# A change to a kernel

A Trainium2 kernel in Tile for eight cores. Each change is traced through the code before it is run; then its result is given, and at the end why.

## The inputs

From the reference program:

~~~python
kernel_name = 'mk_macaron_d1_jaxref_r4_a3cb0b'
~~~

The reference program's inputs, by name, type and shape, before any split over the cores:

~~~text
L0_attn_x: bfloat16 [2, 2048, 256]
L0_attn_Wq: bfloat16 [256, 256]
L0_attn_bq: bfloat16 [256]
L0_attn_Wk: bfloat16 [256, 1024]
L0_attn_bk: bfloat16 [1024]
L0_attn_Wv: bfloat16 [256, 1024]
L0_attn_bv: bfloat16 [1024]
L0_attn_Wo: bfloat16 [1024, 256]
L0_attn_bo: bfloat16 [256]
L0_attn_Wc: bfloat16 [16, 64]
L0_ffn_W_r: bfloat16 [256, 256]
L0_ffn_W_k: bfloat16 [256, 256]
L0_ffn_W_v: bfloat16 [256, 256]
L0_ffn_mu_r: bfloat16 [256]
L0_ffn_mu_k: bfloat16 [256]
~~~

## The kernel

This version passes the check below.

~~~python
import numpy as np
from concourse import bass, mybir
bf16 = mybir.dt.bfloat16
f32 = mybir.dt.float32
AF = mybir.ActivationFunctionType
OP = mybir.AluOpType
ALL = ("core_a", "core_b", "hbm")
G8 = [list(range(8))]
EPS = 1e-5
def input_shard_spec():
    return {
        "L0_attn_x": ("core_a", None, None),
        "L0_attn_Wq": (None, ALL),
        "L0_attn_bq": (ALL,),
        "L0_attn_Wk": (None, ALL),
        "L0_attn_bk": (ALL,),
        "L0_attn_Wv": (None, ALL),
    }
def _select_table():
    t = np.zeros((8, 32, 8), np.float32)
    for c in range(8):
        b, r = divmod(c, 4)
        for i in range(4):
            k = 4 * i + r - 1
            if k >= 0:
                t[c, k, i] = 1.0
                t[c, 8 * (k // 4) + 4 * b + k % 4, 4 + i] = 1.0
    return t
def kernel(tc, ins, outs):
    nc = tc.nc
    x = ins["L0_attn_x"]
    W = {k: ins["L0_ffn_W_" + k] for k in "rkv"}
    table = nc.inline_tensor(_select_table(), name="halo_select")
    from contextlib import ExitStack
    with ExitStack() as es:
        cst = es.enter_context(tc.sbuf_pool(name="cst", bufs=1))
        sm = es.enter_context(tc.sbuf_pool(name="sm", bufs=8))
        wk = es.enter_context(tc.sbuf_pool(name="wk", bufs=4))
        pp = es.enter_context(tc.sbuf_pool(name="pp", bufs=4))
        ps_o = es.enter_context(tc.psum_pool(name="ps_o", bufs=2))
        es_x = es.enter_context(ExitStack())
        ps_x = es_x.enter_context(tc.psum_pool(name="ps_x", bufs=5))
        es.enter_context(tc.manual_schedule())
        def const(shape, dt, name):
            return cst.tile(shape, dt, name=name)
        wld = {k: const([128, 2, 256], bf16, "wld_" + k) for k in "rkv"}
        xb = const([128, 4, 256], bf16, "xb")
        xh = const([16, 256], bf16, "xh")
        sel32 = const([32, 8], f32, "sel32")
        mu = const([128, 2, 2], bf16, "mu")
        wq = const([128, 2, 32], bf16, "wq")
        wc = const([32, 128], bf16, "wc")
        bq = const([32, 1], bf16, "bq")
        bk = const([128, 1], bf16, "bk")
        wkk = const([128, 2, 128], bf16, "wkk")
        wv = const([128, 2, 128], bf16, "wv")
        wo = const([128, 8, 256], bf16, "wo")
        bv = const([128, 8], bf16, "bv")
        bo = const([128, 256], bf16, "bo")
        xa = [const([128, 8, 256], bf16, f"xa{i}") for i in range(4)]
        yr = [const([128, 8, 128], bf16, f"yr{i}") for i in range(4)]
        og = [const([128, 8, 256], bf16, f"og{i}") for i in range(4)]
        hal = const([32, 256], bf16, "hal")
        V = [[const([128, 4, 2, 65], bf16, f"v{b}{i}") for i in range(4)] for b in range(2)]
        ident = const([128, 128], bf16, "ident")
        mhalf = const([128, 4], f32, "mhalf")
        dummy = const([128, 1], f32, "dummy")
        wz = const([128, 512], bf16, "wz")
        nc.vector.memset(wz[:], 0.0)
        nc.vector.memset(ident[:], 1.0)
        nc.vector.memset(mhalf[:], -0.5)
        nc.scalar.dma_start(out=mu[:, 1, :], in_=ins["L0_ffn_mu_k"].rearrange("(a p) -> p a", p=128))
        nc.scalar.dma_start(out=wld["k"][:], in_=W["k"].rearrange("(a p) c -> p a c", p=128))
        nc.scalar.dma_start(out=xh[:], in_=x[0].rearrange("(k p) f -> k p f", p=128)[:, 127, :])
        pid = nc.sync.partition_id()
        rr = nc.sync.snap(pid % 4) if hasattr(nc.sync, "snap") else pid % 4
        xv = x[0].rearrange("(i q p) f -> q p i f", i=4, q=4, p=128)
        nc.sync.dma_start(out=xb[:, 0, :], in_=xv[bass.ds(rr, 1), :, 0, :].rearrange("o p f -> (o p) f"))
        nc.sync.dma_start(out=sel32[:], in_=table[bass.ds(pid, 1), :, :].rearrange("o p f -> (o p) f"))
        nc.scalar.dma_start(out=mu[:, 0, :], in_=ins["L0_ffn_mu_r"].rearrange("(a p) -> p a", p=128))
        nc.scalar.dma_start(out=wld["r"][:], in_=W["r"].rearrange("(a p) c -> p a c", p=128))
        nc.scalar.dma_start(out=wld["v"][:], in_=W["v"].rearrange("(a p) c -> p a c", p=128))
        nc.sync.dma_start(out=xb[:, 1:4, :], in_=xv[bass.ds(rr, 1), :, 1:4, :].rearrange("o p i f -> (o p) i f"))
        warm_t = ps_x.tile([128, 512], f32, tag="warm", bufs=1, name="warm")
        def warm(n, cols=512):
            for _ in range(n):
                nc.tensor.matmul(warm_t[:, 0:cols], lhsT=wz[:, 0:128], rhs=wz[:, 0:cols], start=True, stop=True,
                                 skip_group_check=True)
        warm(8)
        nc.gpsimd.affine_select(out=ident[:], in_=ident[:], pattern=[[-1, 128]], compare_op=OP.is_equal,
                                fill=0.0, base=0, channel_multiplier=1)
        nc.gpsimd.memset(wc[:], 0.0)
        nc.scalar.activation(dummy[:], mhalf[:, 0:1], AF.Exp)
        nc.sync.dma_start(out=wq[:], in_=ins["L0_attn_Wq"].rearrange("(a p) c -> p a c", p=128))
        nc.sync.dma_start(out=wc[0:16, 0:64], in_=ins["L0_attn_Wc"][:, :])
        nc.sync.dma_start(out=wc[16:32, 64:128], in_=ins["L0_attn_Wc"][:, :])
        nc.sync.dma_start(out=bq[:], in_=ins["L0_attn_bq"].rearrange("(p o) -> p o", o=1))
        nc.sync.dma_start(out=bk[:], in_=ins["L0_attn_bk"].rearrange("(p o) -> p o", o=1))
        nc.sync.dma_start(out=wkk[:], in_=ins["L0_attn_Wk"].rearrange("(a p) c -> p a c", p=128))
        nc.sync.dma_start(out=wv[:], in_=ins["L0_attn_Wv"].rearrange("(a p) c -> p a c", p=128))
        nc.sync.dma_start(out=wo[:], in_=ins["L0_attn_Wo"].rearrange("(a p) c -> p a c", p=128))
        nc.sync.dma_start(out=bv[:], in_=ins["L0_attn_bv"].rearrange("(a p) -> p a", p=128))
        nc.sync.dma_start(out=bo[:], in_=ins["L0_attn_bo"][:].partition_broadcast(128))
        cc = es.enter_context(tc.collective(
            replica_groups=G8, sems=16,
            shared_outs=[t[:] for t in xa + yr + og] + [hal[:]]))
        sems = list(cc.sems)
        def bcast(dst, src, **kw):
            s = sems.pop(0)
            inc = cc.remote_dma_broadcast_einops(dst, src, remote_sem=s, **kw)
            cc.wait_inc(s, inc, acquire=[dst])
        x_open = [True]
        early = [True]
        def psum(shape, dt, name):
            if x_open[0]:
                return ps_x.tile(shape, dt, tag="x", name=name)
            return ps_o.tile(shape, dt, tag="o", name=name)
        def copy_out(dst, src):
            if early[0]:
                nc.scalar.copy(dst, src)
            else:
                nc.vector.tensor_copy(dst, src)
        def ln_stats(src, n):
            st = sm.tile([n, 6], f32, name="st", tag="st")
            nc.vector.bn_stats(st[:], src)
            mv = sm.tile([n, 2], f32, name="mv", tag="mv")
            nc.vector.bn_aggr(mv[:], st[:])
            ve = sm.tile([n, 1], f32, name="ve", tag="ve")
            nc.vector.tensor_scalar(ve[:], mv[:, 1:2], EPS, None, op0=OP.add)
            rs = sm.tile([n, 1], f32, name="rs", tag="rs")
            if early[0]:
                nc.gpsimd.tensor_tensor(rs[:], ve[:], mhalf[:n, 0:1], op=OP.pow)
            return mv, rs, ve
        def ln_pow(st, n):
            if not early[0]:
                nc.gpsimd.tensor_tensor(st[1][:], st[2][:], mhalf[:n, 0:1], op=OP.pow)
        def ln_apply(src, dst, st):
            nc.vector.tensor_scalar(dst, src, st[0][:, 0:1], st[1][:], op0=OP.subtract, op1=OP.mult)
        def transposed(src):
            pt = psum([128, 2, 128], bf16, "ptx")
            for ct in range(2):
                nc.tensor.transpose(pt[:, ct, :], src[:, ct * 128:(ct + 1) * 128], ident[:])
            return pt
        wT = {}
        def ffn(xt, resid, out, halo=None):
            pk = psum([128, 2, 128], f32, "pk")
            for s in range(2):
                if s == 1 and halo is not None:
                    halo()
                for jt in range(2):
                    for ct in range(2):
                        nc.tensor.matmul(pk[:, jt, :], lhsT=wT["k"][s][:, ct, jt * 128:(jt + 1) * 128],
                                         rhs=xt[:, ct, 1 - s:129 - s], start=(s == 0 and jt == 0 and ct == 0),
                                         stop=(s == 1 and ct == 1), skip_group_check=True)
            rk = wk.tile([128, 2, 128], bf16, name="rk", tag="rk")
            if early[0]:
                nc.scalar.activation(rk[:], pk[:], AF.Relu)
            else:
                nc.vector.tensor_scalar(rk[:], pk[:], 0.0, None, op0=OP.max)
            pr = psum([128, 256], f32, "pr")
            n = 0
            for s in range(2):
                for ct in range(2):
                    nc.tensor.matmul(pr[:], lhsT=xt[:, ct, 1 - s:129 - s], rhs=wT["r"][s][:, ct, :],
                                     start=(n == 0), stop=(n == 3))
                    n += 1
            if early[0]:
                yield 0.8
            k2 = wk.tile([128, 2, 128], bf16, name="k2", tag="k2")
            nc.vector.tensor_tensor(k2[:], rk[:], rk[:], op=OP.mult)
            th = wk.tile([128, 256], f32, name="th", tag="th")
            nc.scalar.activation(th[:], pr[:], AF.Tanh, scale=0.5)
            if not early[0]:
                yield 0.8
            pv = psum([128, 256], f32, "pv")
            for jt in range(2):
                nc.tensor.matmul(pv[:], lhsT=k2[:, jt, :], rhs=wT["v"][:, jt, :], start=(jt == 0), stop=(jt == 1))
            if early[0]:
                yield 0.3
            u = wk.tile([128, 256], f32, name="u", tag="u")
            nc.vector.scalar_tensor_tensor(u[:], th[:], 1.0, pv[:], op0=OP.add, op1=OP.mult)
            nc.vector.tensor_tensor(out, u[:], resid, op=OP.add)
        xnh = const([16, 256], bf16, "xnh")
        xt1 = [const([128, 2, 129], bf16, f"xt1_{i}") for i in range(4)]
        x1 = [const([128, 256], f32, f"x1_{i}") for i in range(4)]
        phs = const([128, 2, 4], bf16, "phs")
        def stage1(i):
            st = ln_stats(xb[:, i, :], 128)
            yield 0
            assert early[0]
            xn = wk.tile([128, 256], bf16, name="xn", tag="xn")
            ln_apply(xb[:, i, :], xn[:], st)
            pt = transposed(xn)
            if early[0]:
                yield 0.1
            copy_out(xt1[i][:, :, 1:129], pt[:])
            nc.gpsimd.tensor_copy(xt1[i][:, :, 0:1], phs[:, :, i:i + 1])
            yield 0
            yield from ffn(xt1[i], xb[:, i, :], x1[i][:])
            st = ln_stats(x1[i][:], 128)
            yield 0
            if not early[0]:
                ln_pow(st, 128)
                yield 0
            xn2 = wk.tile([128, 256], bf16, name="xn2", tag="xn")
            ln_apply(x1[i][:], xn2[:], st)
            pt = transposed(xn2)
            if early[0]:
                yield 0.1
            xs = wk.tile([128, 2, 128], bf16, name="xs", tag="xs")
            copy_out(xs[:], pt[:])
            if not early[0]:
                yield 0
            bcast(xa[i][:], xs[:].rearrange("p a t -> p (a t)"), repeat="R p f -> S p R f")
        sel = const([32, 8], bf16, "sel")
        muf = const([128, 2, 2], f32, "muf")
        omu = const([128, 2, 2], f32, "omu")
        wT["v"] = const([128, 2, 256], bf16, "wvT")
        for k in "kr":
            wT[k] = (const([128, 2, 256], bf16, f"w{k}T1"), const([128, 2, 256], bf16, f"w{k}T2"))
        def weight_t(k):
            pt = ps_x.tile([128, 2, 256], bf16, tag="x", name="pt")
            for ct in range(2):
                for dt_ in range(2):
                    nc.tensor.transpose(pt[:, ct, dt_ * 128:(dt_ + 1) * 128],
                                        wld[k][:, dt_, ct * 128:(ct + 1) * 128], ident[:])
            return pt
        s1 = [stage1(i) for i in range(4)]
        sth = ln_stats(xh[:], 16)
        nc.vector.tensor_copy(muf[:, 1, :], mu[:, 1, :])
        nc.vector.tensor_scalar(omu[:, 1, :], mu[:, 1, :], -1.0, 1.0, op0=OP.mult, op1=OP.add)
        ptk = weight_t("k")
        for s, m_ in ((0, muf), (1, omu)):
            for ct in range(2):
                nc.scalar.activation(wT["k"][s][:, ct, :], ptk[:, ct, :], AF.Copy, scale=m_[:, 1, ct:ct + 1])
        warm(1)
        next(s1[0])
        ln_apply(xh[:], xnh[:], sth)
        nc.vector.tensor_copy(sel[:], sel32[:])
        nc.vector.tensor_copy(muf[:, 0, :], mu[:, 0, :])
        nc.vector.tensor_scalar(omu[:, 0, :], mu[:, 0, :], -1.0, 1.0, op0=OP.mult, op1=OP.add)
        ptr = weight_t("r")
        for ct in range(2):
            nc.scalar.activation(wT["r"][1][:, ct, :], ptr[:, ct, :], AF.Copy, scale=omu[:, 0, ct:ct + 1])
        ph = ps_x.tile([128, 2, 4], f32, tag="x", name="ph")
        for ct in range(2):
            nc.tensor.matmul(ph[:, ct, :], lhsT=xnh[:, ct * 128:(ct + 1) * 128], rhs=sel[0:16, 0:4],
                             start=True, stop=True)
        next(s1[0])
        nc.vector.tensor_copy(phs[:], ph[:])
        ptv = weight_t("v")
        next(s1[0])
        warm(2, 256)
        nc.vector.tensor_tensor(wT["r"][0][:], ptr[:], muf[:, 0, :].unsqueeze(2).to_broadcast([128, 2, 256]), op=OP.mult)
        nc.scalar.mul(wT["v"][:], ptv[:], 0.25)
        next(s1[1])
        next(s1[0])
        next(s1[0])
        next(s1[1])
        next(s1[1])
        wqT = const([32, 2, 128], bf16, "wqT")
        wqc = const([128, 2, 128], bf16, "wqc")
        bqc = const([128, 1], f32, "bqc")
        bkf = const([128, 1], f32, "bkf")
        bvb = const([128, 8, 128], bf16, "bvb")
        bias_o = const([128, 256], f32, "bias_o")
        x1b = [const([128, 256], f32, f"x1b_{i}") for i in range(4)]
        def prep_q():
            pq = psum([32, 2, 128], bf16, "pq")
            for ct in range(2):
                nc.tensor.transpose(pq[:, ct, :], wq[:, ct, :], ident[:])
            nc.scalar.copy(wqT[:], pq[:])
            yield
            pw = psum([128, 2, 128], f32, "pw")
            for ct in range(2):
                nc.tensor.matmul(pw[:, ct, :], lhsT=wqT[:, ct, :], rhs=wc[:], start=True, stop=True)
            nc.scalar.copy(wqc[:], pw[:])
            pb = psum([128, 1], f32, "pb")
            nc.tensor.matmul(pb[:], lhsT=wc[:], rhs=bq[:], start=True, stop=True)
            nc.scalar.copy(bqc[:], pb[:])
            nc.scalar.copy(bkf[:], bk[:])
        def prep_bias():
            nc.gpsimd.tensor_copy(bvb[:], bv[:].unsqueeze(2).to_broadcast([128, 8, 128]))
            yield 0
            yield 0
            pbo = psum([128, 256], f32, "pbo")
            for kt in range(8):
                nc.tensor.matmul(pbo[:], lhsT=bvb[:, kt, :], rhs=wo[:, kt, :], start=(kt == 0), stop=(kt == 7))
            nc.vector.tensor_tensor(bias_o[:], pbo[:], bo[:], op=OP.add)
            yield 1.0
        qT = [[const([128, 512], bf16, f"qT{b}{i}") for i in range(4)] for b in range(2)]
        kT = [[const([128, 512], bf16, f"kT{b}{i}") for i in range(4)] for b in range(2)]
        Y = [const([128, 8, 128], bf16, f"Y{i}") for i in range(4)]
        rec = const([128, 2, 8, 4], f32, "rec")
        def project(b, i):
            xv_ = xa[i][:].rearrange("p r (a t) -> p a r t", a=2)
            for w_, bias_, dst in ((wqc, bqc, qT[b][i]), (wkk, bkf, kT[b][i])):
                p_ = psum([128, 512], f32, "pqk")
                for ct in range(2):
                    nc.tensor.matmul(p_[:], lhsT=w_[:, ct, :], rhs=xv_[:, ct, 4 * b:4 * b + 4, :],
                                     start=(ct == 0), stop=(ct == 1))
                if early[0] and w_ is wkk:
                    nc.scalar.activation(dst[:], p_[:], AF.Identity, bias=bias_[:])
                else:
                    nc.vector.tensor_scalar(dst[:], p_[:], bias_[:], None, op0=OP.add)
            yield 1.06
            p_ = psum([128, 4, 128], f32, "pvv")
            for q in range(4):
                for ct in range(2):
                    nc.tensor.matmul(p_[:, q, :], lhsT=xv_[:, ct, 4 * b + q, :], rhs=wv[:, ct, :],
                                     start=(ct == 0), stop=(ct == 1))
            nc.vector.tensor_copy(V[b][i][:, :, :, 0:64], p_[:].rearrange("p q (h l) -> p q h l", h=2))
            yield 0.53
        def finalize(i):
            tail = i == 3
            nc.gpsimd.tensor_tensor(x1b[i][:], x1[i][:], bias_o[:], op=OP.add)
            yield 0
            pt = psum([128, 8, 128], bf16, "pty")
            for kt in range(8):
                nc.tensor.transpose(pt[:, kt, :], yr[i][:, kt, :], ident[:])
            yT = wk.tile([128, 8, 128], bf16, name="yT", tag="yT")
            nc.vector.tensor_copy(yT[:], pt[:])
            yield 0.55
            po = psum([128, 256], f32, "po")
            for kt in range(8):
                nc.tensor.matmul(po[:], lhsT=yT[:, kt, :], rhs=wo[:, kt, :], start=(kt == 0), stop=(kt == 7))
            x2 = wk.tile([128, 256], f32, name="x2", tag="x2")
            nc.vector.tensor_tensor(x2[:], po[:], x1b[i][:], op=OP.add)
            st = ln_stats(x2[:], 128)
            yield 1.05
            ln_pow(st, 128)
            yield 0
            xn3 = wk.tile([128, 256], bf16, name="xn3", tag="xn3")
            ln_apply(x2[:], xn3[:], st)
            pt = transposed(xn3)
            xt = wk.tile([128, 2, 129], bf16, name="xt3", tag="xt3")
            copy_out(xt[:, :, 1:129], pt[:])
            yield 0.1
            bcast(hal[8 * i:8 * i + 8, :], xn3[127:128, :], repeat="R p f -> S (R p) f")
            yield 0
            yield 0
            def halo():
                ph = psum([128, 2, 1], f32, "ph3")
                n = 8 * (i + 1)
                for ct in range(2):
                    nc.tensor.matmul(ph[:, ct, :], lhsT=hal[0:n, ct * 128:(ct + 1) * 128],
                                     rhs=sel[0:n, 4 + i:5 + i], start=True, stop=True)
                nc.vector.tensor_copy(xt[:, :, 0:1], ph[:])
            ob = wk.tile([128, 256], bf16, name="ob", tag="ob")
            if not tail:
                halo()
                yield 0.05
            yield from ffn(xt, x2[:], ob[:], halo=halo if tail else None)
            yield 0
            bcast(og[i][:], ob[:], repeat="R p f -> S p R f")
            for b in range(2):
                nc.sync.dma_start(out=outs[0][b, 512 * i:512 * i + 512, :].rearrange("(r p) f -> p r f", p=128),
                                  in_=og[i][:, 4 * b:4 * b + 4, :])
        steps = [(b, g, p) for g in range(8) for b in range(2) for p in range(g + 1)]
        S_t, P_t, acc_t = {}, {}, {}
        def qk(t):
            b, g, p = steps[t]
            S = S_t[t] = ps_s.tile([128, 2, 512], f32, tag="S", name="S")
            for kt in range(2):
                d = 128 if (p == g and kt == 1) else 0
                ki, kq = divmod(2 * p + kt, 4)
                for h in range(2):
                    hs = slice(64 * h, 64 * h + 64)
                    nc.tensor.matmul(S[:, h, 256 * kt:256 * kt + 256 - d],
                                     lhsT=kT[b][ki][hs, kq * 128:(kq + 1) * 128],
                                     rhs=qT[b][g // 2][hs, 256 * (g % 2) + d:256 * (g % 2) + 256],
                                     start=True, stop=True)
        def softexp(t):
            b, g, p = steps[t]
            S = S_t.pop(t)
            P = P_t[t] = pp.tile([128, 2, 512], bf16, tag="P", name="P")
            n = 384 if p == g else 512
            nc.scalar.activation(P[:, :, 0:n], S[:, :, 0:n], AF.Exp, scale=0.125)
            if p == g:
                for kt in range(2):
                    nc.gpsimd.affine_select(out=P[:, :, 256 * kt:256 * kt + 128], in_=P[:, :, 256 * kt:256 * kt + 128],
                                            pattern=[[0, 2], [1, 128]], compare_op=OP.is_ge, fill=0.0,
                                            base=0, channel_multiplier=-1)
        def av(t):
            b, g, p = steps[t]
            P = P_t.pop(t)
            if p == 0:
                acc_t[(b, g)] = [ps_a.tile([128, 2, 2, 65], f32, tag=f"acc{z}", name=f"acc{z}") for z in range(2)]
            acc = acc_t[(b, g)]
            for kt in range(2):
                ki, kq = divmod(2 * p + kt, 4)
                for h in range(2):
                    for qb in range(2):
                        if p == g and kt == 1 and qb == 0:
                            continue
                        col = 256 * kt + 128 * qb - (128 if p == g and kt == 1 else 0)
                        for z in range(2):
                            zs = slice(64 * z, 64 * z + 64)
                            nc.tensor.matmul(acc[z][:, h, qb, :], lhsT=P[zs, h, col:col + 128],
                                             rhs=V[b][ki][zs, kq, h, :],
                                             start=(p == 0 and kt == 0 and h == 0 and qb == 0),
                                             stop=(p == g and kt == qb), skip_group_check=True)
            if p == g:
                lo = wk.tile([128, 2, 2, 65], f32, name="lo", tag="lo")
                nc.vector.tensor_copy(lo[:], acc[0][:])
                u = wk.tile([128, 2, 2, 65], f32, name="su", tag="su")
                nc.vector.tensor_tensor(u[:], lo[:], acc[1][:], op=OP.add)
                rc = rec[:, b, g, :].rearrange("p (h q) -> p h q", h=2)
                nc.vector.reciprocal(rc, u[:, :, :, 64])
                i = g // 2
                s0 = 4 * b + 2 * (g % 2)
                nc.vector.tensor_tensor(
                    Y[i][:, s0:s0 + 2, :].rearrange("p q (h l) -> p h q l", h=2), u[:, :, :, 0:64],
                    rc.unsqueeze(3).to_broadcast([128, 2, 2, 64]), op=OP.mult)
        def hop(task):
            for c in task:
                return c
            return None
        def drain(task):
            for _ in task:
                pass
        pq_ = prep_q()
        hop(s1[0])
        hop(s1[1])
        hop(s1[2])
        hop(pq_)
        hop(s1[0])
        warm(2, 256)
        hop(s1[0])
        hop(s1[1])
        hop(s1[2])
        hop(s1[1])
        hop(s1[2])
        drain(pq_)
        hop(s1[3])
        hop(s1[2])
        hop(s1[1])
        hop(s1[1])
        hop(s1[2])
        hop(s1[3])
        hop(s1[3])
        proj = {(b, i): project(b, i) for i in range(4) for b in range(2)}
        hop(proj[(0, 0)])
        hop(s1[2])
        for b in range(2):
            for i in range(4):
                nc.gpsimd.memset(V[b][i][:, :, :, 64:65], 1.0)
        es_x.close()
        x_open[0] = False
        ps_s = es.enter_context(tc.psum_pool(name="ps_s", bufs=2))
        ps_a = es.enter_context(tc.psum_pool(name="ps_a", bufs=1))
        qk(0)
        hop(proj[(0, 0)])
        hop(proj[(1, 0)])
        hop(s1[2])
        early[0] = False
        bias_task = prep_bias()
        active = [proj[(1, 0)], s1[2]]
        waiting = [proj[(0, 1)], s1[3], proj[(1, 1)], bias_task, proj[(0, 2)], proj[(1, 2)], proj[(0, 3)], proj[(1, 3)]]
        start_at = {}
        sends = {}
        credit = 0.0
        turn = 0
        def run_background(credit):
            nonlocal turn
            done = set()
            while credit > 0:
                while len(active) < 2 and waiting:
                    active.append(waiting.pop(0))
                cand = [a_ for a_ in active if id(a_) not in done]
                if not cand:
                    break
                task = cand[turn % len(cand)]
                c = hop(task)
                if c is None:
                    active.remove(task)
                else:
                    done.add(id(task))
                    credit -= c
                    turn += 1
            return credit
        for t in range(len(steps)):
            b, g, p = steps[t]
            if t + 1 < len(steps):
                b1, g1, p1 = steps[t + 1]
                if p1 == 0 and g1 % 2 == 0:
                    drain(s1[g1 // 2])
                    drain(proj[(b1, g1 // 2)])
                qk(t + 1)
            softexp(t)
            for i in sends.pop(t, ()):
                bcast(yr[i][:], Y[i][:], rearrange="R p S f -> S p R f")
            if t in start_at:
                drain(bias_task)
                waiting.append(start_at.pop(t))
            credit = min(credit + (0.45 if p < g else 0.35), 1.0)
            late = t >= 1 and steps[t - 1][2] == 0
            if late:
                credit = run_background(credit)
            if t >= 1:
                av(t - 1)
                bb, gg, p_ = steps[t - 1]
                if bb == 1 and gg % 2 == 1 and p_ == gg and gg < 7:
                    sends[t + 2] = [gg // 2]
                    start_at[t + 4] = finalize(gg // 2)
            if not late:
                credit = run_background(credit)
        av(len(steps) - 1)
        for task in active + waiting:
            drain(task)
        bcast(yr[3][:], Y[3][:], rearrange="R p S f -> S p R f")
        early_tail = True
        drain(finalize(3))
~~~

## The check

Each version is built for the chip and then run in the instruction-level simulator with its race detector on. The run must end, and the outputs must be finite and agree with the reference within bounds. A version can fail by a data race, a semaphore race, a deadlock, NaN or inf, wrong values, a read of memory that it has not written, or a refusal by the build. The simulator fills memory that was never written with NaN and refuses most reads of bytes that still belong to an earlier tile. Tile gives a tile its slot at its first write; tiles of one tag take their slots in the order in which the code first writes them, while other ready work may be reordered; a deadlock over slots is found when the kernel is built.

## Change 1, to the kernel above

~~~diff
--- before.py
+++ after.py
@@ -17,7 +17,7 @@
         "L0_attn_Wv": (None, ALL),
     }
 def _select_table():
-    t = np.zeros((8, 32, 8), np.float32)
+    t = np.zeros((8, 32, 24), np.float32)
     for c in range(8):
         b, r = divmod(c, 4)
         for i in range(4):
@@ -25,6 +25,7 @@
             if k >= 0:
                 t[c, k, i] = 1.0
                 t[c, 8 * (k // 4) + 4 * b + k % 4, 4 + i] = 1.0
+                t[c, 4 * b + k % 4, 8 + 4 * (k // 4) + i] = 1.0
     return t
 def kernel(tc, ins, outs):
     nc = tc.nc
@@ -35,18 +36,19 @@
     with ExitStack() as es:
         cst = es.enter_context(tc.sbuf_pool(name="cst", bufs=1))
         sm = es.enter_context(tc.sbuf_pool(name="sm", bufs=8))
-        wk = es.enter_context(tc.sbuf_pool(name="wk", bufs=4))
+        wk = es.enter_context(tc.sbuf_pool(name="wk", bufs=3))
         pp = es.enter_context(tc.sbuf_pool(name="pp", bufs=4))
-        ps_o = es.enter_context(tc.psum_pool(name="ps_o", bufs=2))
-        es_x = es.enter_context(ExitStack())
+        es_p = es.enter_context(ExitStack())
+        es_p.enter_context(tc.manual_schedule())
+        ps_o = es_p.enter_context(tc.psum_pool(name="ps_o", bufs=2))
+        es_x = es_p.enter_context(ExitStack())
         ps_x = es_x.enter_context(tc.psum_pool(name="ps_x", bufs=5))
-        es.enter_context(tc.manual_schedule())
         def const(shape, dt, name):
             return cst.tile(shape, dt, name=name)
         wld = {k: const([128, 2, 256], bf16, "wld_" + k) for k in "rkv"}
         xb = const([128, 4, 256], bf16, "xb")
         xh = const([16, 256], bf16, "xh")
-        sel32 = const([32, 8], f32, "sel32")
+        sel32 = const([32, 24], f32, "sel32")
         mu = const([128, 2, 2], bf16, "mu")
         wq = const([128, 2, 32], bf16, "wq")
         wc = const([32, 128], bf16, "wc")
@@ -61,6 +63,13 @@
         yr = [const([128, 8, 128], bf16, f"yr{i}") for i in range(4)]
         og = [const([128, 8, 256], bf16, f"og{i}") for i in range(4)]
         hal = const([32, 256], bf16, "hal")
+        fl = const([1, 16], f32, "fl")
+        fr = const([1, 8, 16], f32, "fr")
+        bad = const([1, 1], mybir.dt.int32, "bad")
+        ones = const([128, 1], bf16, "ones")
+        Y2 = const([128, 8, 4, 128], bf16, "Y2")
+        yr2 = const([128, 8, 4, 128], bf16, "yr2")
+        hal2 = const([8, 1024], bf16, "hal2")
         V = [[const([128, 4, 2, 65], bf16, f"v{b}{i}") for i in range(4)] for b in range(2)]
         ident = const([128, 128], bf16, "ident")
         mhalf = const([128, 4], f32, "mhalf")
@@ -90,6 +99,8 @@
         nc.gpsimd.affine_select(out=ident[:], in_=ident[:], pattern=[[-1, 128]], compare_op=OP.is_equal,
                                 fill=0.0, base=0, channel_multiplier=1)
         nc.gpsimd.memset(wc[:], 0.0)
+        nc.gpsimd.memset(fl[:], 0.0)
+        nc.gpsimd.memset(ones[:], 1.0)
         nc.scalar.activation(dummy[:], mhalf[:, 0:1], AF.Exp)
         nc.sync.dma_start(out=wq[:], in_=ins["L0_attn_Wq"].rearrange("(a p) c -> p a c", p=128))
         nc.sync.dma_start(out=wc[0:16, 0:64], in_=ins["L0_attn_Wc"][:, :])
@@ -102,8 +113,8 @@
         nc.sync.dma_start(out=bv[:], in_=ins["L0_attn_bv"].rearrange("(a p) -> p a", p=128))
         nc.sync.dma_start(out=bo[:], in_=ins["L0_attn_bo"][:].partition_broadcast(128))
         cc = es.enter_context(tc.collective(
-            replica_groups=G8, sems=16,
-            shared_outs=[t[:] for t in xa + yr + og] + [hal[:]]))
+            replica_groups=G8, sems=20,
+            shared_outs=[t[:] for t in xa + yr + og] + [hal[:], fr[:], yr2[:], hal2[:]]))
         sems = list(cc.sems)
         def bcast(dst, src, **kw):
             s = sems.pop(0)
@@ -212,7 +223,7 @@
             if not early[0]:
                 yield 0
             bcast(xa[i][:], xs[:].rearrange("p a t -> p (a t)"), repeat="R p f -> S p R f")
-        sel = const([32, 8], bf16, "sel")
+        sel = const([32, 24], bf16, "sel")
         muf = const([128, 2, 2], f32, "muf")
         omu = const([128, 2, 2], f32, "omu")
         wT["v"] = const([128, 2, 256], bf16, "wvT")
@@ -419,6 +430,26 @@
         def drain(task):
             for _ in task:
                 pass
+        def guard_flag():
+            good = wk.tile([128, 64], f32, name="good", tag="good")
+            recf = rec[:].rearrange("p b g q -> p (b g q)")
+            nc.vector.tensor_scalar(good[:], recf, 1e-15, None, op0=OP.is_ge)
+            nc.vector.scalar_tensor_tensor(good[:], recf, 1e15, good[:], op0=OP.is_le, op1=OP.mult)
+            cnt = sm.tile([128, 1], f32, name="cnt", tag="cnt")
+            nc.vector.tensor_reduce(cnt[:], good[:], axis=mybir.AxisListType.X, op=OP.add)
+            cntb = sm.tile([128, 1], bf16, name="cntb", tag="cntb")
+            nc.vector.tensor_copy(cntb[:], cnt[:])
+            yield 0
+            pc = psum([1, 1], f32, "pc")
+            nc.tensor.matmul(pc[:], lhsT=cntb[:], rhs=ones[:], start=True, stop=True)
+            nc.vector.tensor_copy(fl[:, 0:1], pc[:])
+            yield 0
+            bcast(fr[:], fl[:], repeat="R p f -> S p R f")
+            yield 0
+        def guard_load():
+            tot = sm.tile([1, 1], f32, name="tot", tag="tot")
+            nc.vector.tensor_reduce(tot[:], fr[:, :, 0], axis=mybir.AxisListType.X, op=OP.add)
+            nc.vector.tensor_scalar(bad[:], tot[:], 8 * 128 * 64 - 0.5, None, op0=OP.is_lt)
         pq_ = prep_q()
         hop(s1[0])
         hop(s1[1])
@@ -447,8 +478,8 @@
                 nc.gpsimd.memset(V[b][i][:, :, :, 64:65], 1.0)
         es_x.close()
         x_open[0] = False
-        ps_s = es.enter_context(tc.psum_pool(name="ps_s", bufs=2))
-        ps_a = es.enter_context(tc.psum_pool(name="ps_a", bufs=1))
+        ps_s = es_p.enter_context(tc.psum_pool(name="ps_s", bufs=2))
+        ps_a = es_p.enter_context(tc.psum_pool(name="ps_a", bufs=1))
         qk(0)
         hop(proj[(0, 0)])
         hop(proj[(1, 0)])
@@ -509,5 +540,102 @@
         for task in active + waiting:
             drain(task)
         bcast(yr[3][:], Y[3][:], rearrange="R p S f -> S p R f")
-        early_tail = True
-        drain(finalize(3))
+        fin = finalize(3)
+        gf = guard_flag()
+        hop(fin)
+        drain(gf)
+        hop(fin)
+        hop(fin)
+        hop(fin)
+        hop(fin)
+        hop(fin)
+        guard_load()
+        drain(fin)
+        es_p.close()
+        flag = nc.values_load(bad[0:1, 0:1], min_val=0, max_val=1)
+        with tc.If(flag == 1, preferred_fallthrough_block=False):
+            with ExitStack() as ex:
+                ex.enter_context(tc.manual_schedule())
+                early[0] = True
+                x_open[0] = True
+                ps_big = ex.enter_context(tc.psum_pool(name="ps_big", bufs=1))
+                ps_x = ex.enter_context(tc.psum_pool(name="ps_r", bufs=3))
+                rb = ex.enter_context(tc.sbuf_pool(name="rb", bufs=1))
+                r1 = ex.enter_context(tc.sbuf_pool(name="r1", bufs=1))
+                for b in range(2):
+                    for j in range(16):
+                        n = 128 * (j + 1)
+                        qi, qq = divmod(j, 4)
+                        for h in range(2):
+                            hs = slice(64 * h, 64 * h + 64)
+                            Sp = ps_big.tile([128, 2048], f32, tag="big", name="Sp")
+                            for k0 in range(0, n, 512):
+                                kn = min(512, n - k0)
+                                nc.tensor.matmul(Sp[:, k0:k0 + kn], lhsT=qT[b][qi][hs, qq * 128:qq * 128 + 128],
+                                                 rhs=kT[b][k0 // 512][hs, 0:kn], start=True, stop=True)
+                            Ss = rb.tile([128, 2048], f32, tag="Ss", name="Ss")
+                            for k0 in range(0, n, 512):
+                                kn = min(512, n - k0)
+                                nc.vector.tensor_scalar(Ss[:, k0:k0 + kn], Sp[:, k0:k0 + kn], 0.125, None, op0=OP.mult)
+                            nc.gpsimd.affine_select(out=Ss[:, n - 128:n], in_=Ss[:, n - 128:n], pattern=[[-1, 128]],
+                                                    compare_op=OP.is_ge, fill=-3e38, base=0, channel_multiplier=1)
+                            nm = sm.tile([128, 1], f32, name="nm", tag="nm")
+                            nc.vector.tensor_reduce(nm[:], Ss[:, 0:n], axis=mybir.AxisListType.X, op=OP.max)
+                            nc.vector.tensor_scalar(nm[:], nm[:], -1.0, None, op0=OP.mult)
+                            Pq = rb.tile([128, 2048], bf16, tag="Pq", name="Pq")
+                            l_ = sm.tile([128, 1], f32, name="l_", tag="l_")
+                            nc.scalar.activation(Pq[:, 0:n], Ss[:, 0:n], AF.Exp, bias=nm[:], accum_out=l_[:])
+                            rl = sm.tile([128, 1], f32, name="rl", tag="rl")
+                            nc.vector.reciprocal(rl[:], l_[:])
+                            PT = rb.tile([128, 16, 128], bf16, tag="PT", name="PT")
+                            for k0 in range(0, j + 1, 8):
+                                m = min(8, j + 1 - k0)
+                                pt = ps_x.tile([128, 8, 128], bf16, tag="x", name="ptp")
+                                for k in range(m):
+                                    nc.tensor.transpose(pt[:, k, :], Pq[:, (k0 + k) * 128:(k0 + k + 1) * 128], ident[:])
+                                nc.vector.tensor_copy(PT[:, k0:k0 + m, :], pt[:, 0:m, :])
+                            pa = ps_x.tile([128, 64], f32, tag="x", name="pa")
+                            for k in range(j + 1):
+                                nc.tensor.matmul(pa[:], lhsT=PT[:, k, :], rhs=V[b][k // 4][:, k % 4, h, 0:64],
+                                                 start=(k == 0), stop=(k == j))
+                            nc.vector.tensor_scalar(Y2[:, 4 * b + qq, qi, 64 * h:64 * h + 64], pa[:], rl[:], None, op0=OP.mult)
+                bcast(yr2[:].rearrange("p r i f -> p r (i f)"), Y2[:].rearrange("p r i f -> p r (i f)"),
+                      rearrange="R p S f -> S p R f")
+                og2 = r1.tile([128, 4, 256], bf16, name="og2_", tag="og2_")
+                xn4 = r1.tile([128, 4, 256], bf16, name="xn4", tag="xn4")
+                x2s = r1.tile([128, 4, 256], f32, name="x2s", tag="x2s")
+                xts = r1.tile([128, 4, 2, 129], bf16, name="xts", tag="xts")
+                for i in range(4):
+                    pt = ps_x.tile([128, 8, 128], bf16, tag="x", name="pty2")
+                    for kt in range(8):
+                        nc.tensor.transpose(pt[:, kt, :], yr2[:, kt, i, :], ident[:])
+                    yT = wk.tile([128, 8, 128], bf16, name="yT", tag="yT")
+                    nc.vector.tensor_copy(yT[:], pt[:])
+                    po = ps_x.tile([128, 256], f32, tag="x", name="po2")
+                    for kt in range(8):
+                        nc.tensor.matmul(po[:], lhsT=yT[:, kt, :], rhs=wo[:, kt, :], start=(kt == 0), stop=(kt == 7))
+                    nc.vector.tensor_tensor(x2s[:, i, :], po[:], x1b[i][:], op=OP.add)
+                    st = ln_stats(x2s[:, i, :], 128)
+                    ln_apply(x2s[:, i, :], xn4[:, i, :], st)
+                    pt = ps_x.tile([128, 2, 128], bf16, tag="x", name="ptx2")
+                    for ct in range(2):
+                        nc.tensor.transpose(pt[:, ct, :], xn4[:, i, ct * 128:(ct + 1) * 128], ident[:])
+                    nc.vector.tensor_copy(xts[:, i, :, 1:129], pt[:])
+                bcast(hal2[:], xn4[127:128, :, :].rearrange("p i f -> p (i f)"), repeat="R p f -> S (R p) f")
+                for i in range(4):
+                    ph = ps_x.tile([128, 2, 1], f32, tag="x", name="ph4")
+                    for ct in range(2):
+                        for q in range(i + 1):
+                            nc.tensor.matmul(ph[:, ct, :], lhsT=hal2[:, q * 256 + ct * 128:q * 256 + (ct + 1) * 128],
+                                             rhs=sel[0:8, 8 + 4 * q + i:9 + 4 * q + i], start=(q == 0), stop=(q == i))
+                    nc.vector.tensor_copy(xts[:, i, :, 0:1], ph[:])
+                    for _ in ffn(xts[:, i], x2s[:, i, :], og2[:, i, :]):
+                        pass
+                s_og = sems.pop(0)
+                inc = sum(cc.remote_dma_broadcast_einops(xa[i][:], og2[:, i, :], remote_sem=s_og,
+                                                         repeat="R p f -> S p R f") for i in range(4))
+                cc.wait_inc(s_og, inc, acquire=[xa[i][:] for i in range(4)])
+                for b in range(2):
+                    for i in range(4):
+                        nc.sync.dma_start(out=outs[0][b, 512 * i:512 * i + 512, :].rearrange("(r p) f -> p r f", p=128),
+                                          in_=xa[i][:, 4 * b:4 * b + 4, :])
~~~

### Trace

1. Hunks in order.
   - `_select_table` widens from 8 to 24 columns and gains an entry at row `4*b + k%4`, column `8 + 4*(k//4) + i`.
   - `wk` goes from 4 slots to 3.
   - A nested stack `es_p` now owns `manual_schedule`, `ps_o`, `es_x`, `ps_s` and `ps_a`.
   - `sel32` and `sel` widen to 24.
   - New constants: `fl, fr, bad, ones, Y2, yr2, hal2`. Two gpsimd memsets are added.
   - `sems` goes from 16 to 20, and `shared_outs` gains three tensors.
   - `guard_flag` and `guard_load` are new. The tail interleaves them with `finalize(3)`, closes `es_p`, loads a register, and opens a `tc.If` holding a full recomputation.

2. Table. k = 4i + r - 1 runs from 0 to 14. The largest new column is 8 + 4*3 + 3 = 23 and the largest new row is 4 + 3 = 7. Old readers use columns 0:4 and `4 + i:5 + i`, at most column 7, so their values are unchanged. The inline tensor, `sel32` and `sel` are all 24 wide, so the DMA and the cast have matching shapes.

3. `wk` with 3 slots: can a fourth first write precede a reader of the first tile? Each reused tag is checked in emitted order.
   - In the prologue `rk` is read after the 0.8 yield. The prologue emits rk0, k2_0/th_0, then u0, then rk1, k2_1/th_1, u1 before s1[2] writes th_2. rk2 is written after rk1 has been read. At most two tiles are live.
   - `xn`, `lo` and `su` are written and read within one hop.
   - `xs` in the late phase crosses one yield, with at most two tasks in that phase.
   - `yT, x2, xn3, xt3, ob` belong to `finalize`. `while len(active) < 2` keeps at most two of those started, and `finalize(3)` starts after every other task is drained. Two live of three.
   - Inside the If, each `ffn` is run to its end before the next.
   
   Every slot is freed by instructions emitted earlier, so no cycle arises here.

4. SBUF space, bytes per partition.
   - Constants. Weights, inputs and biases through `bo`: 11,772. `xa`, `yr`, `og` and `hal`: 41,472. New tensors: 582 + 8,192 + 8,192 + 2,048 = 19,014. `V`: 8,320. `ident`, `mhalf`, `dummy` and `wz`: 1,300. `xnh`, `xt1`, `x1` and `phs`: 6,688. `sel`, `muf`, `omu` and `wT`: 5,200. `wqT` through `x1b`: 8,200. `qT`, `kT`, `Y` and `rec`: 24,832. Together about 126,800.
   - `wk`: 14 tags total 11,044; times 3 is 33,132.
   - `pp` is 8,192. `sm` is about 2,560.
   - `rb`: 8,192 + 4,096 + 4,096 = 16,384. `r1`: 2,048 + 2,048 + 4,096 + 2,064 = 10,256.
   
   The sum is about 197,300 plus small padding. The Trainium skill's SBUF page leaves about 208 KiB, that is 212,992. It fits with some 15 KB spare.

5. PSUM. In the main phase `ps_o` takes 2 banks, `ps_s` 2*2 = 4, `ps_a` 2: eight, as before. `pc` is a [1,1] tile of tag `o`, used and released before `pty`. In the If, after `es_p.close()`, `ps_big` takes [128,2048] f32 = 4 banks and `ps_r` 3: seven. `ptp` at [128,8,128] bf16 is exactly 2 KiB. Each `Sp` matmul writes at most 512 f32 columns starting at a multiple of 512, one bank.

6. Semaphore count. Broadcasts of `xa`, `yr`, `hal` and `og` take 4 each, 16. `fr`, `yr2`, `hal2` and `s_og` add 4. Twenty pops from a list of 20; none runs dry. Each of the first 19 has one broadcast and one wait. `s_og` has four sends and one wait for their summed `inc`, so only the full sum lets it pass.

7. `guard_flag`. `rec` is [128,2,8,4]; `av` writes [b,g] for b 0..1 and g 0..7, all 64 values, and the last `av` is emitted before the tail. `good` is written in full, then updated in place at the same addresses. `cnt` is f32, at most 64, exact in bf16. The matmul contracts 128 partitions of `cntb` against `ones`, memset in the preamble, giving 8192 in f32 PSUM. Vector copies it to `fl[:, 0:1]`; the other 15 columns hold zeros from `nc.gpsimd.memset(fl[:], 0.0)`. So the send reads no unwritten byte, and GpSimd touches no PSUM.

8. `fr` read. `bcast(fr[:], fl[:], repeat="R p f -> S p R f")` maps [1,16] from eight ranks to [1,8,16], and `cc.wait_inc(s, inc, acquire=[dst])` orders later reads. `guard_load` comes after it and sums `fr[:, :, 0]`: 8*8192 = 65536, exact. `is_lt` 65535.5 writes 0 into int32 `bad`. Could the flag be 1? That needs a denominator outside 1e-15..1e15, and the unguarded softmax already matches the reference on these inputs. The forecast flag is 0, and every core sees the same sum, so the branch agrees across cores.

9. Tail order. `finalize(3)` yields: after `x1b`, after `yT`, after stats, after pow, after `xt`, after the `hal` send, then three more. The first hop reaches the first yield, and five more reach the sixth. `bcast(yr[3])` precedes all of them. `early[0]` is still False until `drain(fin)` has ended, so `ln_pow` and the late `ffn` branch run as before. Each core sends before each of its waits in the same order, so no cross-core cycle appears.

10. Scope changes. `es_p.close()` leaves `ps_a`, `ps_s`, `es_x` (already closed), `ps_o`, then `manual_schedule`, while `cc` stays open. This differs from strict nesting with `cc`, which was entered inside the manual schedule. The printed lines do not show whether the builder objects. `ps_x = ...` in the If rebinds the same local that `psum` closes over, so `ffn` there draws from `ps_r`.

11. The branch must still build. `qT`/`kT` slices share partitions `hs`. `affine_select` works on SBUF `Ss`. The `Exp` input, `bias` and `accum_out` are f32 in SBUF. `PT[:, k, :]` against V's [128,64] gives [128,64]. Transposes from bf16 go to bf16 PSUM. `xts[:, i]` is [128,2,129], as `ffn` indexes it. `ph4`'s two groups run one after the other, so the second start clears bits only after the first group is complete. `Y2` is covered: 4b + qq in 0..7, qi in 0..3, both halves. Operands are legal.

12. Reuse of `xa` in the branch: could a remote write overtake a reader? The readers are the projections, and every core has since received `yr`, `fr`, `yr2` and `hal2` data from all others, which places those reads earlier. At flag 0 this code does not run in any case.

13. Weighing. Counts, banks, slots and bytes all close. What remains is builder behaviour around `tc.If` with collective calls inside, and closing the manual schedule before `cc`. The riskiest new access is the read of `fr` by `guard_load`, closed by `cc.wait_inc(s, inc, acquire=[dst])`. The forecast is a pass; a build refusal would be the next likeliest result.

Verdict before the run: it passes the check (chance of passing: 71 in 100).

### Result

The version deadlocked.

~~~text
concourse.bass_interp.DeadlockException: Deadlock detected!
Tile yr2_148 (needed by I-201, InstRemoteDMABroadcastHostgenTriggerAnt from kernel.py::115) is waiting for a slot of tag 'yr2' (without tag= or offset=, a tile's tag is its name) of pool 'cst' (bufs=1); all of that tag's slots are held by yr2_136.
If the tiles on a line above must be live at the same time, raise bufs= for their tag or give some of them another tag.
Core 0, ins I-202, InstRegisterAlu from kernel.py::115 deadlocked waiting for instruction I-201, InstRemoteDMABroadcastHostgenTriggerAnt from kernel.py::115 to start in instruction I-202
Core 0, ins I-228, InstTensorTensor from kernel.py::143 deadlocked waiting for instruction I-202, InstRegisterAlu from kernel.py::115 to start in instruction I-228
Core 0, ins I-248, InstTensorTensor from kernel.py::143 deadlocked waiting for instruction I-228, InstTensorTensor from kernel.py::143 to start in instruction I-248
Core 0, ins I-249, InstTensorScalarPtr from kernel.py::149 deadlocked waiting for instruction I-228, InstTensorTensor from kernel.py::143 to complete in instruction I-249
Core 0, ins I-250, InstTensorCopy from kernel.py::250 deadlocked waiting for instruction I-249, InstTensorScalarPtr from kernel.py::149 to start in instruction I-250
Core 0, ins I-251, InstTensorCopy from kernel.py::251 deadlocked waiting for instruction I-250, InstTensorCopy from kernel.py::250 to start in instruction I-251
Core 0, ins I-252, InstTensorScalarPtr from kernel.py::252 deadlocked waiting for instruction I-251, InstTensorCopy from kernel.py::251 to start in instruction I-252
Core 0, ins I-258, InstActivation from kernel.py::255 deadlocked waiting for instruction I-252, InstTensorScalarPtr from kernel.py::252 to complete in instruction I-258
Core 0, ins I-259, InstActivation from kernel.py::255 deadlocked waiting for instruction I-252, InstTensorScalarPtr from kernel.py::252 to complete in instruction I-259
[cut]
~~~

## Trying a fix

The message says that `yr2_148`, needed by I-201 at line 115 (the collective's entry, with `yr2[:]` in `shared_outs`), waits for the one slot of tag `yr2` in pool `cst`, held by `yr2_136`. `const` passes only `name=`, so the name is the tag. The list `yr` already names its third tile through `f"yr{i}"` as `yr2`; the added line `yr2 = const([128, 8, 4, 128], bf16, "yr2")` repeats it. Both are shared outputs needed at entry, and `yr[2]` is used much later, so its slot cannot be freed first. The listed core 0 waits trace back to I-201; the rest is cut. Both need storage at once, hence distinct names; `bufs=2` for the whole pool `cst` would double every constant. `"Y2"` repeats the slip against `f"Y{i}"` and is renamed too.

~~~diff
--- before.py
+++ after.py
@@ -68,6 +68,6 @@
         bad = const([1, 1], mybir.dt.int32, "bad")
         ones = const([128, 1], bf16, "ones")
-        Y2 = const([128, 8, 4, 128], bf16, "Y2")
-        yr2 = const([128, 8, 4, 128], bf16, "yr2")
+        Y2 = const([128, 8, 4, 128], bf16, "Yfull")
+        yr2 = const([128, 8, 4, 128], bf16, "yrfull")
         hal2 = const([8, 1024], bf16, "hal2")
         V = [[const([128, 4, 2, 65], bf16, f"v{b}{i}") for i in range(4)] for b in range(2)]
~~~

With `Yfull` and `yrfull`, no printed `cst` name occurs twice, so the collective's entry gets every shared tile a slot of its own. Separate slots cost what step 4 of the trace already counted, about 197,300 bytes of about 208 KiB per partition. The deadlock came at the start and may have hidden a fault in the tail: the flag read, closing `es_p` before `cc`, or the sends inside `tc.If`. That remains the chief risk; a pass is more likely than not. Chance of passing: 77 in 100.

The patched version passed the check.

The run confirms that the two new names end the deadlock and that nothing it hid fails the check on its inputs. Step 8 infers flag 0 for them and the run prints no flag, so the pass does not show that the values computed inside `tc.If` are right. The patched version was not run on a chip. Only two name strings changed, so the patch cures the fault for the check, adds no order and gives up no part of the change, at 4,096 more reserved bytes per partition. The `Yfull` rename was not tested alone, so its need is not proven.

## Why change 1 failed

The deciding rule is in the message: without `tag=` or `offset=`, a tile's tag is its name. Tiles of one tag with `bufs=1` take turns in a single slot. Before the change every formatted name in `cst` was distinct, so each constant had a slot for the whole kernel. Two buffers in one `shared_outs` list cannot take turns.

On a chip. The build stops while the instructions are being ordered, so no program exists and nothing reaches a chip.

The trace in hindsight. No step compared the new `cst` names with the old ones. Step 1 listed "`fl, fr, bad, ones, Y2, yr2, hal2`" only as new constants. Step 3 tested slots for `wk` alone, and its "no cycle arises here" never visited `cst`, which has one slot per tag.

Step 4 counted `yr` and `yr2`, and `Y` and `Y2`, as separate buffers. That sum describes the patched version. With shared tags sized to the larger tile, the failing version reserved 4,096 bytes less (two old 2,048-byte tiles).

Expanding `f"yr{i}"` and `f"Y{i}"` for i = 2, beside `cst.tile(shape, dt, name=name)`, would have shown both collisions.

Step 13's "Counts, banks, slots and bytes all close" was therefore false. It put the remaining risk on `tc.If` and on closing the manual schedule before `cc`; the patched version keeps both and passes.

To carry over. When a change adds named tiles to a `bufs=1` pool that tags by name, expand every formatted name already used there and compare. For each match, check whether both tiles must be live at once.
